# Reordering the last routing step: rank matmul, final LayerNorm, token count and weight conversions in the DONE body

A Trainium2 kernel in raw Bass, reviewed for correctness before it was run.

## The reference

~~~python
import numpy as np
import jax
import jax.numpy as jnp
def _softmax(x, axis=-1):
    return jax.nn.softmax(x, axis=axis)
def _gelu(x):
    return jax.nn.gelu(x, approximate=True)
def _silu(x):
    return jax.nn.silu(x)
def _sigmoid(x):
    return jax.nn.sigmoid(x)
def _layernorm(x, axis=-1, eps=1e-05):
    m = jnp.mean(x, axis=axis, keepdims=True)
    v = jnp.var(x, axis=axis, keepdims=True)
    return (x - m) / jnp.sqrt(v + eps)
def _scatter_add(tgt, idx, src, axis=0):
    return tgt.at[idx].add(src)
def _segment_sum(src, seg, n):
    return jax.ops.segment_sum(src, seg, n)
kernel_name = 'mk_xattn_ffn_d1_seqx_r4_d72ffb'
def setup_inputs(seed: int=0):
    np.random.seed(seed)
    _w = jnp.asarray
    def _rec_inputs():
        import jax
        import jax.numpy as jnp
        _rk = jax.random.key(seed)
        x = -0.000125 + 0.9999 * jax.random.normal(jax.random.fold_in(_rk, 1), (8, 112, 512), jnp.float32)
        _lenS = 112 - jax.random.randint(jax.random.fold_in(_rk, 7), (8,), 0, max(1, 112 // 4) + 1, jnp.int32)
        _lenS2 = 375 - jax.random.randint(jax.random.fold_in(_rk, 8), (8,), 0, max(1, 375 // 4) + 1, jnp.int32)
        _ctx_2048P = jax.random.normal(jax.random.fold_in(_rk, 11), (8, 16, 512), jnp.float32)
        _ctx_2048c = jax.random.dirichlet(jax.random.fold_in(_rk, 511), 0.3 * jnp.ones((16,), jnp.float32), (8, 375))
        _ctx_2048t = jnp.einsum('bsk,bkd->bsd', _ctx_2048c, _ctx_2048P)
        _ctx_2048t = _ctx_2048t * jax.lax.rsqrt(jnp.mean(jnp.square(_ctx_2048t)) + 1e-12) * 0.953939
        ctx_2048 = 1.72703e-05 + 1.00003 * (_ctx_2048t + 0.3 * jax.random.normal(jax.random.fold_in(_rk, 611), (8, 375, 512), jnp.float32))
        return (x, ctx_2048)
    x, ctx_2048 = _rec_inputs()
    def _L0_xattn_setup():
        import jax, jax.numpy as jnp
        import numpy as np
        DIM = 512
        NH = 16
        HD = DIM // NH
        EPS = 1e-06
        IMG_LEN = 257
        def rms_norm(x, w, eps=EPS):
            xf = x.astype(jnp.float32)
            y = xf * jax.lax.rsqrt(jnp.mean(xf * xf, axis=-1, keepdims=True) + eps)
            return y.astype(x.dtype) * w
        def linear(x, w, b):
            return jnp.einsum('blc,oc->blo', x, w) + b
        def attention(q, k, v):
            scale = 1.0 / jnp.sqrt(jnp.asarray(HD, q.dtype))
            scores = jnp.einsum('bqhd,bkhd->bhqk', q, k) * scale
            probs = jax.nn.softmax(scores, axis=-1)
            return jnp.einsum('bhqk,bkhd->bqhd', probs, v)
        key = jax.random.key(seed)
        ks = jax.random.split(key, 12)
        B, L = (2, 2048)
        s = 0.02
        inp = {'x': jax.random.normal(ks[0], (B, L, DIM), jnp.float32), 'context': jax.random.normal(ks[1], (B, 769, DIM), jnp.float32), 'q_w': jax.random.normal(ks[2], (DIM, DIM), jnp.float32) * s, 'q_b': jnp.zeros((DIM,), jnp.float32), 'k_w': jax.random.normal(ks[3], (DIM, DIM), jnp.float32) * s, 'k_b': jnp.zeros((DIM,), jnp.float32), 'v_w': jax.random.normal(ks[4], (DIM, DIM), jnp.float32) * s, 'v_b': jnp.zeros((DIM,), jnp.float32), 'k_img_w': jax.random.normal(ks[5], (DIM, DIM), jnp.float32) * s, 'k_img_b': jnp.zeros((DIM,), jnp.float32), 'v_img_w': jax.random.normal(ks[6], (DIM, DIM), jnp.float32) * s, 'v_img_b': jnp.zeros((DIM,), jnp.float32), 'o_w': jax.random.normal(ks[7], (DIM, DIM), jnp.float32) * s, 'o_b': jnp.zeros((DIM,), jnp.float32), 'norm_q_w': jnp.ones((DIM,), jnp.float32), 'norm_k_w': jnp.ones((DIM,), jnp.float32), 'norm_k_img_w': jnp.ones((DIM,), jnp.float32)}
        return inp
    _L0_xattn_all = _L0_xattn_setup()
    _L0_xattn_in = {k: v for k, v in _L0_xattn_all.items() if k in ('q_w', 'q_b', 'k_w', 'k_b', 'v_w', 'v_b', 'k_img_w', 'k_img_b', 'v_img_w', 'v_img_b', 'o_w', 'o_b', 'norm_q_w', 'norm_k_w', 'norm_k_img_w')}
    del _L0_xattn_all
    def _L0_ffn_setup():
        import jax, jax.numpy as jnp
        import numpy as np
        B, S, D = (4, 256, 512)
        H = 1024
        NE = 8
        TOPK = 2
        key = jax.random.key(seed)
        ks = jax.random.split(key, 9)
        s = lambda fan_in: 1.0 / np.sqrt(fan_in)
        return {'x': jax.random.normal(ks[0], (B, S, D), dtype=jnp.float32), 'W1': jax.random.normal(ks[1], (NE, D, H), dtype=jnp.float32) * s(D), 'b1': jnp.zeros((NE, H), dtype=jnp.float32), 'W2': jax.random.normal(ks[2], (NE, H, H), dtype=jnp.float32) * s(H), 'b2': jnp.zeros((NE, H), dtype=jnp.float32), 'W3': jax.random.normal(ks[3], (NE, H, D), dtype=jnp.float32) * s(H), 'b3': jnp.zeros((NE, D), dtype=jnp.float32), 'Wg': jax.random.normal(ks[4], (D, NE), dtype=jnp.float32) * s(D), 'bg': jnp.zeros((NE,), dtype=jnp.float32)}
    _L0_ffn_all = _L0_ffn_setup()
    _L0_ffn_in = {k: v for k, v in _L0_ffn_all.items() if k in ('W1', 'b1', 'W2', 'b2', 'W3', 'b3', 'Wg', 'bg')}
    del _L0_ffn_all
    return {'x': x, 'ctx_2048': ctx_2048, 'L0_xattn_q_w': _L0_xattn_in['q_w'], 'L0_xattn_q_b': _L0_xattn_in['q_b'], 'L0_xattn_k_w': _L0_xattn_in['k_w'], 'L0_xattn_k_b': _L0_xattn_in['k_b'], 'L0_xattn_v_w': _L0_xattn_in['v_w'], 'L0_xattn_v_b': _L0_xattn_in['v_b'], 'L0_xattn_k_img_w': _L0_xattn_in['k_img_w'], 'L0_xattn_k_img_b': _L0_xattn_in['k_img_b'], 'L0_xattn_v_img_w': _L0_xattn_in['v_img_w'], 'L0_xattn_v_img_b': _L0_xattn_in['v_img_b'], 'L0_xattn_o_w': _L0_xattn_in['o_w'], 'L0_xattn_o_b': _L0_xattn_in['o_b'], 'L0_xattn_norm_q_w': _L0_xattn_in['norm_q_w'], 'L0_xattn_norm_k_w': _L0_xattn_in['norm_k_w'], 'L0_xattn_norm_k_img_w': _L0_xattn_in['norm_k_img_w'], 'L0_ffn_W1': _L0_ffn_in['W1'], 'L0_ffn_b1': _L0_ffn_in['b1'], 'L0_ffn_W2': _L0_ffn_in['W2'], 'L0_ffn_b2': _L0_ffn_in['b2'], 'L0_ffn_W3': _L0_ffn_in['W3'], 'L0_ffn_b3': _L0_ffn_in['b3'], 'L0_ffn_Wg': _L0_ffn_in['Wg'], 'L0_ffn_bg': _L0_ffn_in['bg']}
def reference(x, ctx_2048, L0_xattn_q_w, L0_xattn_q_b, L0_xattn_k_w, L0_xattn_k_b, L0_xattn_v_w, L0_xattn_v_b, L0_xattn_k_img_w, L0_xattn_k_img_b, L0_xattn_v_img_w, L0_xattn_v_img_b, L0_xattn_o_w, L0_xattn_o_b, L0_xattn_norm_q_w, L0_xattn_norm_k_w, L0_xattn_norm_k_img_w, L0_ffn_W1, L0_ffn_b1, L0_ffn_W2, L0_ffn_b2, L0_ffn_W3, L0_ffn_b3, L0_ffn_Wg, L0_ffn_bg):
    import jax
    import jax.numpy as jnp
    def _L0_xattn_ref(x, context, q_w, q_b, k_w, k_b, v_w, v_b, k_img_w, k_img_b, v_img_w, v_img_b, o_w, o_b, norm_q_w, norm_k_w, norm_k_img_w):
        import jax, jax.numpy as jnp
        import numpy as np
        DIM = 512
        NH = 16
        HD = DIM // NH
        EPS = 1e-06
        IMG_LEN = 257
        def rms_norm(x, w, eps=EPS):
            xf = x.astype(jnp.float32)
            y = xf * jax.lax.rsqrt(jnp.mean(xf * xf, axis=-1, keepdims=True) + eps)
            return y.astype(x.dtype) * w
        def linear(x, w, b):
            return jnp.einsum('blc,oc->blo', x, w) + b
        def attention(q, k, v):
            scale = 1.0 / jnp.sqrt(jnp.asarray(HD, q.dtype))
            scores = jnp.einsum('bqhd,bkhd->bhqk', q, k) * scale
            probs = jax.nn.softmax(scores, axis=-1)
            return jnp.einsum('bhqk,bkhd->bqhd', probs, v)
        B, L, _ = x.shape
        ctx_img = context[:, :IMG_LEN]
        ctx_txt = context[:, IMG_LEN:]
        q = rms_norm(linear(x, q_w, q_b), norm_q_w).reshape(B, L, NH, HD)
        k = rms_norm(linear(ctx_txt, k_w, k_b), norm_k_w).reshape(B, -1, NH, HD)
        v = linear(ctx_txt, v_w, v_b).reshape(B, -1, NH, HD)
        k_img = rms_norm(linear(ctx_img, k_img_w, k_img_b), norm_k_img_w).reshape(B, -1, NH, HD)
        v_img = linear(ctx_img, v_img_w, v_img_b).reshape(B, -1, NH, HD)
        img_x = attention(q, k_img, v_img)
        txt_x = attention(q, k, v)
        out = (txt_x + img_x).reshape(B, L, DIM)
        return linear(out, o_w, o_b)
    def _L0_ffn_ref(x, W1, b1, W2, b2, W3, b3, Wg, bg):
        import jax, jax.numpy as jnp
        import numpy as np
        B, S, D = (4, 256, 512)
        H = 1024
        NE = 8
        TOPK = 2
        gate_logits = jnp.einsum('bsd,dn->bsn', x, Wg) + bg
        gate_weights = jax.nn.softmax(gate_logits, axis=-1)
        topv, topi = jax.lax.top_k(gate_weights, TOPK)
        h = jax.nn.gelu(jnp.einsum('bsd,ndh->nbsh', x, W1) + b1[:, None, None, :], approximate=False)
        h = jax.nn.gelu(jnp.einsum('nbsh,nhf->nbsf', h, W2) + b2[:, None, None, :], approximate=False)
        eo = jnp.einsum('nbsf,nfd->nbsd', h, W3) + b3[:, None, None, :]
        comb = jnp.sum(jax.nn.one_hot(topi, NE, dtype=x.dtype) * topv[..., None], axis=-2)
        out = jnp.einsum('nbsd,bsn->bsd', eo, comb)
        return out
    x = x + _L0_xattn_ref(_layernorm(x, axis=-1), ctx_2048, L0_xattn_q_w, L0_xattn_q_b, L0_xattn_k_w, L0_xattn_k_b, L0_xattn_v_w, L0_xattn_v_b, L0_xattn_k_img_w, L0_xattn_k_img_b, L0_xattn_v_img_w, L0_xattn_v_img_b, L0_xattn_o_w, L0_xattn_o_b, L0_xattn_norm_q_w, L0_xattn_norm_k_w, L0_xattn_norm_k_img_w)
    x = x + _L0_ffn_ref(_layernorm(x, axis=-1), L0_ffn_W1, L0_ffn_b1, L0_ffn_W2, L0_ffn_b2, L0_ffn_W3, L0_ffn_b3, L0_ffn_Wg, L0_ffn_bg)
    return x
_drawn_inputs = setup_inputs
def setup_inputs(seed=0):
    import zlib
    import numpy as np
    out = dict(_drawn_inputs(seed))
    spreads = {'L0_xattn_q_b': (0.0, 0.455),
     'L0_xattn_k_b': (0.0, 0.8),
     'L0_xattn_v_b': (0.0, 0.1),
     'L0_xattn_k_img_b': (0.0, 0.8),
     'L0_xattn_v_img_b': (0.0, 0.1),
     'L0_xattn_o_b': (0.0, 0.1),
     'L0_xattn_norm_q_w': (1.0, 0.6),
     'L0_xattn_norm_k_w': (1.0, 0.6),
     'L0_xattn_norm_k_img_w': (1.0, 0.6),
     'L0_ffn_b1': (0.0, 0.445),
     'L0_ffn_b2': (0.0, 0.302),
     'L0_ffn_b3': (0.0, 0.1),
     'L0_ffn_bg': (0.0, 0.1)}
    factors = {}
    for name, (base, spread) in spreads.items():
        noise = np.random.default_rng([zlib.crc32(name.encode()), seed]).standard_normal(out[name].shape)
        drawn = base * np.exp(spread * noise) if base else spread * noise
        out[name] = jnp.asarray(drawn.astype(out[name].dtype))
    for name, factor in factors.items():
        out[name] = (out[name] * factor).astype(out[name].dtype)
    return out
~~~

## The kernel before

This version passed the check below.

Parts that the change does not touch are left out, as marked.

~~~python
from contextlib import ExitStack
import concourse.bass as bass
from concourse import mybir
F32 = mybir.dt.float32
F32R = mybir.dt.float32r
U32 = mybir.dt.uint32
I32 = mybir.dt.int32
ALU = mybir.AluOpType
ACT = mybir.ActivationFunctionType
AX = mybir.AxisListType
P = 128
B, L, D = 8, 112, 512
NC = D // P
NH, HD = 16, 32
IMG, KEYS = 257, 375
TXT = KEYS - IMG
IMGE = IMG + 1
KT = 3
TAIL = KEYS - 2 * P
KP = KEYS + 1
TOK = L + KEYS
E, H = 8, 1024
T = B * L
BLOCK = 256
STEP = P
OVER = -(-(T - BLOCK) // STEP)
MAX_BLOCKS = E + max(min(OVER * m, m + (2 * T - m * (BLOCK + 1)) // STEP) for m in range(1, 2 * T // (BLOCK + 1) + 1))
ENTRIES = 24
REGION = 9 * P
ROW = 528
FAR = 4096
PIECE = 2048
PIECES = 8
LN_EPS, RMS_EPS = 1e-5, 1e-6
WQ, WKI, WK, WVI, WV, WO = range(6)
V_QB, V_KB, V_KIB, V_VB, V_VIB, V_NQ, V_NK, V_NKI = range(8)
BIG = ("k0", "k1", "kt", "o", "qt", "k2", "k3", "v0", "v1", "v2")
FILL = {0: [("k0", 0, 4)], 1: [("k1", 0, 4)], 2: [("kt", 0, 2)], 3: [("kt", 2, 4)], 4: [("o", 0, 2), ("kx", 0, 1)],
# ... lines 39 to 41 left out
EVACUATE_AT = {1: ["k0"], 2: ["k1"], 4: ["kt"], 5: ["xT"], 8: ["qt"], 9: ["k2"], 12: ["v0"], 13: ["rb"], 14: ["v1"]}
CHUNKS = [range(0, 4), range(4, 8)] + [range(8 + 2 * i, 10 + 2 * i) for i in range(4)]
KEYS_AT = {14: (1, 0), 0: (2, -1), 1: (3, -1)}
ORDER = (WQ, WK, WKI, WVI, WV)
BIG_FIRST = ("qt", "kt", "k0", "k1", "k2", "k3", "v0", "v1", "v2")
OUT_HIGH_AT = {1: 0, 2: 1, 8: 2, 9: 3}
OUT_LOW_AT = {2: 0, 3: 1, 9: 2, 10: 3}
KEYS_HIGH_AT = {1: 1, 5: 2, 8: 3}
KEYS_LOW_AT = {2: 1, 6: 2, 10: 3}
SQUARES_AT = {1: "k0", 2: "k1", 5: "kx", 9: "k2", 10: "k3"}
LAG = 2
FIRST, LAST, DONE = 0, B - 1, B
BUSY_AT = {LAST: {h: 2 for h in range(1, 16)}, DONE: {0: 2, 1: 2, 2: 4, 6: 2, 12: 2, 15: 8}}
LOGITS_AT = lambda b: 13 if b == LAST else 15
def tile_use(name, b):
    i = BIG.index(name)
    o = BIG.index("o")
    each = len(BIG)
    if b < FIRST:
        g = BIG_FIRST.index(name)
    elif b == FIRST:
        g = (each - 1) * (b - FIRST + 1) + i - (i > o)
# ... lines 64 to 66 left out
PARTS = (slice(0, IMGE), slice(IMG, KEYS))
FILLS = BLOCK // P
def cross_attention_moe(nc, x, ctxT, ctx_last, wT, vecs, o_b, wg, bg, experts, b12, b3, out):
    with ExitStack() as ctx:
        def sb(name, shape, dt=F32):
            return ctx.enter_context(nc.sbuf_tensor(name, shape, dt))
        def psum(name, shape):
            return ctx.enter_context(nc.psum_tensor(name, shape, F32))
        def sem(name):
            return ctx.enter_context(nc.semaphore(name))
        slots_d = nc.dram_tensor("slots_d", (E * REGION, ROW), F32).ap()
        rows_out = out.rearrange("b l d -> (b l) d")
        vlast_d = nc.dram_tensor("vlast_d", (B, D), F32).ap()
# ... lines 80 to 167 left out
        EH = [w2[:, i * PIECE:(i + 1) * PIECE] for i in range(4)]
        EL = [w2[:, (4 + i) * PIECE:(5 + i) * PIECE] for i in range(4)]
# ... lines 170 to 181 left out
        S = {n: sem(n) for n in (
# ... lines 183 to 216 left out
        def _(sp):
# ... lines 218 to 249 left out
            for e in range(E):
                sp.dma_start(slots_d[e * REGION:e * REGION + BLOCK, :].rearrange("(p r) d -> p r d", p=P),
                             rows[:, 1, :].unsqueeze(1).to_broadcast([P, FILLS, ROW])).then_inc(S["zero_stored"], 16)
            def body(b, p):
                if has_heads(b):
# ... lines 255 to 267 left out
                if fixed(b, LAST):
                    sp.wait_ge(S["pv_ready"], NC * LAST)
                    sp.wait_ge(S["cl_done"], 2 * B)
                    sp.wait_ge(S["k_done"], NC * B)
                    for pc in range(3):
                        sp.dma_start(raw[pc], experts[0, pc]).then_inc(raw_in[pc], 16)
                if has_tail(b):
                    taken(sp, "o", b)
                    sp.dma_start(out[b - 1], x1[0:L, :]).then_inc(S["x1_stored"], 16)
                if has_heads(b):
                    if has_tail(b):
# ... lines 279 to 282 left out
            sp.dma_start(raw[3], experts[0, 3]).then_inc(raw_in[3], 16)
            sp.wait_ge(scattered[0], 32 * (B // 2))
            sp.wait_ge(scattered[1], 32 * (B // 2))
            sp.dma_start(xs, slots_d[0:BLOCK, :].rearrange("(t p) d -> p t d", p=P)).then_inc(S["xs_in"], 16)
            sp.wait_ge(S["slots_done"], 1)
# ... lines 288 to 320 left out
        def _(pool):
# ... lines 322 to 328 left out
            pool.wait_ge(S["consts"], 2)
            pool.tensor_copy(rows[:, 1, D:D + 1].bitcast(U32), far[:, :]).then_inc(S["zeroed"], 1)
            def rstd(b_count, mv, ve, rs, tag):
                pool.wait_ge(S[tag + "_mv"], b_count)
                pool.tensor_tensor(ve[0:L, :], mv[0:L, 1:2], lneps[0:L, :], ALU.add).then_inc(S[tag + "_var"], 1)
                pool.wait_ge(S[tag + "_var"], b_count)
                pool.tensor_tensor(rs[0:L, :], ve[0:L, :], mhalf[0:L, 0:1], ALU.pow).then_inc(S[tag + "_rstd"], 1)
            def square(name, b, p):
# ... lines 337 to 344 left out
                else:
                    c = int(name[1])
                    to, of = sq[:, c, L:L + IMG], kn[1 - p][:, c, 0:IMG]
                pool.tensor_tensor(to, of, of, ALU.mult).then_inc(S["squares"], 1)
            def split_keys(b, p, c):
                pool.wait_ge(S["k_done"], NC * b + c + 1)
# ... lines 351 to 365 left out
            def fill_region(e):
# ... lines 367 to 369 left out
                for t in range(FILLS):
                    pool.indirect_dma_start(
                        out=slots_d, out_offset=bass.IndirectOffsetOnAxis(ap=fillu[:, t, e:e + 1], axis=0),
                        in_=rows[:, 0, :], in_offset=None).then_inc(S["filled"], 16)
            def add_block(j):
                tiles_of = range(2 if j < E else 1)
# ... lines 376 to 387 left out
                for t in tiles_of:
                    pool.indirect_dma_start(
                        out=sofar_out[:, t, :], out_offset=None, in_=rows_out,
                        in_offset=bass.IndirectOffsetOnAxis(ap=tok[:, t:t + 1], axis=0),
                        bounds_check=T - 1, oob_is_err=False).then_inc(S["gathered"], 16)
                if j < E:
                    fill_region(j)
                for t in tiles_of:
                    pool.wait_ge(S["row_done"], rows_before + t + 1)
                    pool.indirect_dma_start(
                        out=rows_out, out_offset=bass.IndirectOffsetOnAxis(ap=tok[:, t:t + 1], axis=0),
                        in_=ys[:, t, :], in_offset=None, bounds_check=T - 1, oob_is_err=False).then_inc(S["added"], 16)
            def add_overflow(j, used):
                with pool.If(used > j):
                    add_block(j)
                    if j + 1 < MAX_BLOCKS:
                        add_overflow(j + 1, used)
            def count(r):
                pool.wait_ge(S["rank_ready"], r + 1)
                pool.tensor_tensor(sofar[0:L, :], sofar[0:L, :], msk[0:L, :], ALU.add).then_inc(S["g_sofar"], 1)
            def scatter(r):
                pool.wait_ge(S["lg_max"], r + 1)
                pool.tensor_copy(rows[0:L, r % 2, D:D + 1].bitcast(U32), ids[0:L, r:r + 1]).then_inc(S["id_set"], 1)
                if r < LAST:
                    count(r)
                pool.wait_ge(S["id_set"], r + 1)
                pool.wait_ge(S["slotu_done"], r + 1)
                for c in range(2):
                    pool.indirect_dma_start(
                        out=slots_d, out_offset=bass.IndirectOffsetOnAxis(ap=slotu[0:L, r % 2, c:c + 1], axis=0),
                        in_=rows[0:L, r % 2, :], in_offset=None).then_inc(scattered[r % 2], 16)
                if r == LAST:
                    count(r)
            def rms_power(b):
                pool.wait_ge(S["ms_read"], b + 2)
                pool.tensor_tensor(rr[:, :], msb[:, :], mhalf[:, :], ALU.pow).then_inc(S["r_done"], 1)
            def first():
                rstd(1, mv1, ve1, rs1, "ln1")
                pool.wait_ge(S["c_in"], 16)
                for i in range(2):
                    pool.tensor_copy(c_part(cH)[i], cr[:, :, PARTS[i]]).then_inc(S[("ch0_done", "ch1_done")[i]], 1)
                pool.dma_start(obr[:, :], o_b.rearrange("(a d) -> a d", a=1).partition_broadcast(P)).then_inc(S["small_in"], 16)
# ... lines 430 to 439 left out
            def body(b, p):
                for h in range(NH):
# ... lines 442 to 451 left out
                    if h == (0 if fixed(b, DONE) else 3) and has_tail(b):
                        if fixed(b, FIRST + 1):
                            pool.wait_ge(S["small_in"], 64)
                        pool.wait_ge(S["xr_in"], 16 * b)
                        pool.tensor_tensor(xr[0:L, :], xr[0:L, :], obr[0:L, :], ALU.add).then_inc(S["xr_ob"], 1)
                    if h == (8 if fixed(b, DONE) else 4) and has_route(b):
                        if fixed(b, FIRST + 2):
# ... lines 459 to 477 left out
            scatter(LAST)
            pool.wait_ge(scattered[0], 32 * (B // 2))
            pool.memset(rows[:, 0, :], 0.0).then_inc(S["zeroed"], 1)
            pool.wait_ge(S["zeroed"], 2)
            pool.tensor_copy(rows[:, 0, D:D + 1].bitcast(U32), far[:, :]).then_inc(S["zeroed"], 1)
            pool.wait_ge(S["x1_stored"], 16 * B)
            pool.wait_ge(S["slots_done"], 1)
# ... lines 485 to 489 left out
        def _(act):
# ... lines 491 to 496 left out
            def evacuate(name, b, p):
# ... lines 498 to 502 left out
                if name == "rb":
                    act.wait_ge(S["rb_mm"], b + 2)
                    if not fixed(b, -1):
                        act.wait_ge(S["k_done"], NC * (b + 1))
                    act.activation(rms[:, :], pvb[:, 0:TOK], ACT.Copy).then_inc(S["rb_read"], 1)
                    return
                bank, cnt = tile_use(name, b)
                act.wait_ge(tile_ready[bank], cnt + 1)
                if name in ("v0", "v1", "v2"):
                    t = int(name[1])
                    rows = P if t < 2 else TAIL
                    act.activation(vn[1 - p][0:rows, t, :], tiles[0:rows, bank, :], ACT.Copy).then_inc(tile_free[bank], 1)
                if name in ("qt", "kt"):
                    rows = L if name == "qt" else TXT
                    act.activation(xn[0:rows, :], tiles[0:rows, bank, :], ACT.Copy).then_inc(tile_free[bank], 1)
                if name in ("k0", "k1", "k2", "k3"):
                    c = int(name[1])
# ... lines 520 to 541 left out
            def gate_exp(r):
                act.wait_ge(S["lg_max"], r + 1)
                act.activation(ex[0:L, :], lg[0:L, :], ACT.Exp, bias=lmax[0:L, :], accum_out=gsum[0:L, :]).then_inc(S["g_exp"], 1)
            def convert(use, slot):
                act.wait_ge(raw_in[slot], 16 * (use + 1))
                act.activation(EH[slot], raw[slot], ACT.Copy).then_inc(S["eh_done"], 1)
# ... lines 548 to 570 left out
            def body(b, p):
                for h in range(NH):
# ... lines 573 to 592 left out
                    if h == 12 and has_tail(b):
                        act.wait_ge(S["gate_in"], b)
                        act.activation(xt, pvb[:, 0:NC * L].rearrange("p (c q) -> p c q", c=NC), ACT.Copy).then_inc(S["xt_done"], 1)
                    if h % 4 == 0 and has_heads(b):
                        weigh(b, p, h)
                    if h == 0 and has_route(b) and not fixed(b, DONE):
                        gate_exp(b - 2)
                    if h == 15 and fixed(b, LAST):
                        gate_exp(b - 1)
                    if fixed(b, DONE) and h == 3:
                        for pc in range(3):
                            convert(0, pc)
                    if fixed(b, FIRST) and h == 1:
                        act.wait_ge(S["vlast_mm"], 1)
                        act.activation(vlast, pvb[0:B, :], ACT.Copy).then_inc(S["vlast_sb"], 1)
                        act.wait_ge(S["vbias_done"], 1)
            first()
            bodies(body)
            gate_exp(LAST)
            def split_input(j, n):
                act.wait_ge(S["xT_ready"], j + 1)
# ... lines 614 to 645 left out
        def _(dve):
# ... lines 647 to 649 left out
            dve.memset(kn[0][:, :, KEYS:KP], 0.0)
            dve.tensor_scalar(ident[:, :], iota[:, :], pidx[:, 0:1], None, ALU.is_equal).then_inc(S["nq_done"], 1)
            dve.wait_ge(S["nq_done"], 1)
            dve.tensor_scalar(sofar[:, :], iota[:, 0:E], float(REGION), ident[:, 0:1], ALU.mult, ALU.mult)
            dve.tensor_scalar(ids[:, :], iota[:, 0:B], float(L), pidx[:, 0:1], ALU.mult, ALU.add)
            dve.tensor_scalar(upper[:, :], iota[:, :], pidx[:, 0:1], None, ALU.is_gt).then_inc(S["nq_done"], 1)
            dve.wait_ge(S["vec_in"], 16)
            dve.tensor_scalar(nq[:, :], vec[:, V_NQ, :], float(HD) ** -0.5, None, ALU.mult).then_inc(S["nq_done"], 1)
            dve.tensor_tensor(vbias[:, :], vec[:, V_VB, :], vec[:, V_VIB, :], ALU.add).then_inc(S["vbias_done"], 1)
            def split_ctx_low(n, i):
                dve.wait_ge(S[("ch0_done", "ch1_done")[i]], n)
                dve.tensor_tensor(c_part(cL)[i], cr[:, :, PARTS[i]], c_part(cH)[i].bitcast(F32), ALU.subtract).then_inc(S["cl_done"], 1)
            def ln_stats(count, src, st, mv, tag):
                dve.bn_stats(st[0:L, :], src[0:L, :]).then_inc(S[tag + "_stats"], 1)
                dve.wait_ge(S[tag + "_stats"], count)
                dve.sem_inc(S["aggr"], 1)
                dve.bn_aggr(mv[0:L, :], st[0:L, :]).then_inc(S[tag + "_mv"], 1)
            def ln_apply(count, dst, src, mv, rs, tag, done):
                dve.wait_ge(S[tag + "_rstd"], count)
                dve.tensor_scalar(dst, src[0:L, :], mv[0:L, 0:1], rs[0:L, 0:1], ALU.subtract, ALU.mult).then_inc(S[done], 1)
            def split_weights(i, k):
                dve.wait_ge(S["wh_done"], 2 * i + k + 1)
# ... lines 672 to 676 left out
            def normalise_keys(p, c):
                k = kn[p][:, c, :]
                dve.scalar_tensor_tensor(k[:, 0:IMG], k[:, 0:IMG], vec[:, V_NKI, c:c + 1], rms[:, L:L + IMG], ALU.mult, ALU.mult)
                dve.scalar_tensor_tensor(k[:, IMG:KEYS], k[:, IMG:KEYS], vec[:, V_NK, c:c + 1], rms[:, L + IMG:TOK],
                                         ALU.mult, ALU.mult).then_inc(S["k_done"], 1)
            def take_o(b):
                bank, cnt = tile_use("o", b)
# ... lines 684 to 686 left out
                dve.wait_ge(S["xr_ob"], b)
                dve.tensor_tensor(x1[0:L, :], tiles[0:L, bank, :], xr[0:L, :], ALU.add).then_inc(tile_free[bank], 1)
            def take_x(b):
                dve.wait_ge(S["xh_done"], b + 2)
                dve.tensor_tensor(xs2[:, 1, :, :], pvb[:, 0:NC * L].rearrange("p (c q) -> p c q", c=NC),
                                  xs2[:, 0, :, :].bitcast(F32), ALU.subtract).then_inc(S["xT_read"], 1)
            def take_q(b, p):
                dve.wait_ge(S["q_mm"], b + 2)
                dve.tensor_tensor(qn[:, 1 - p, :, :], pvb[:, 0:NC * L].rearrange("p (c q) -> p c q", c=NC),
                                  vec[:, V_QB, :].unsqueeze(2).to_broadcast([P, NC, L]), ALU.add).then_inc(S["q_read"], 1)
            def take_kx(b, p):
                dve.wait_ge(S["kx_mm"], b + 2)
                dve.tensor_tensor(kn[1 - p][:, :, IMG:KEYS], pvb[:, 0:NC * TXT].rearrange("p (c k) -> p c k", c=NC),
                                  vec[:, V_KB, :].unsqueeze(2).to_broadcast([P, NC, TXT]), ALU.add).then_inc(S["kx_read"], 1)
            def take_ms(b):
                dve.wait_ge(S["ms_mm"], b + 2)
                dve.tensor_scalar(msb[:, :], pvb[:, 0:4], 1.0 / D, RMS_EPS, ALU.mult, ALU.add).then_inc(S["ms_read"], 1)
            def normalise_queries(b, p):
                dve.wait_ge(S["rb_read"], b + 2)
# ... lines 706 to 709 left out
            def add_squares(b, i):
                dve.wait_ge(S["squares"], (NC + 2) * (b + 2) - 1 + i)
                dve.tensor_tensor(sq[:, i, :], sq[:, i, :], sq[:, i + 2, :], ALU.add).then_inc(S["sum_a"], 1)
            def add_sums(b):
                dve.wait_ge(S["sum_a"], 2 * (b + 2))
                dve.tensor_tensor(sq[:, 0, :], sq[:, 0, :], sq[:, 1, :], ALU.add).then_inc(S["sum_b"], 1)
            def split_keys_low(b, p, c):
                dve.wait_ge(S["kh_done"], NC * b + c + 1)
# ... lines 718 to 721 left out
            def maxima(b, g, i):
                dve.wait_ge(S["s_ready"], NC * b + g + 1)
                of = nmax[0:L, g % 2, 2 * i:2 * i + 2, :]
                dve.tensor_reduce(of[:, :, 0], scores[0:L, 2 * i:2 * i + 2, 0:IMG], AX.X, ALU.max, negate=True)
                dve.tensor_reduce(of[:, :, 1], scores[0:L, 2 * i:2 * i + 2, IMG:KEYS], AX.X, ALU.max, negate=True).then_inc(S["max_done"], 1)
            def invert_sums(b, h):
                dve.wait_ge(S["exp_done"], NH * b + h + 1)
# ... lines 729 to 731 left out
                dve.tensor_scalar(probs[0:L, s, IMG:KEYS], probs[0:L, s, IMG:KEYS], rsum[0:L, g, s, 1:2], None,
                                  ALU.mult).then_inc(S["normal_txt"], 1)
            def attended(b, g):
                dve.wait_ge(S["pv_ready"], NC * b + g + 1)
                dve.tensor_scalar(af[:, :], pvb[:, 0:L], vbias[:, g:g + 1], None, ALU.add).then_inc(S["a_done"], 1)
            def attended_low(b, g):
                dve.wait_ge(S["ah_done"], NC * b + g + 1)
                dve.tensor_tensor(a2[:, 1, g, :], af[:, :], a2[:, 0, g, :].bitcast(F32), ALU.subtract).then_inc(S["al_done"], 1)
            def convert(q, slot):
                dve.wait_ge(S["eh_done"], q + 1)
                dve.tensor_tensor(EL[slot], raw[slot], EH[slot].bitcast(F32), ALU.subtract).then_inc(S["el_done"], 1)
            bc = lambda ap, shape: ap.to_broadcast(shape)
            def gate_weights(r):
                dve.wait_ge(S["g_exp"], r + 1)
                dve.reciprocal(grec[0:L, :], gsum[0:L, :]).then_inc(S["g_inv"], 1)
                dve.wait_ge(S["g_inv"], r + 1)
                dve.tensor_scalar(weights_of(r % 2), ex[0:L, :], grec[0:L, 0:1], None, ALU.mult).then_inc(S["g_weights"], 1)
                dve.wait_ge(S["g_weights"], r + 1)
                dve.max(top[0:L, :], weights_of(r % 2)).then_inc(S["g_top"], 1)
            def gate_choice(r):
# ... lines 752 to 755 left out
                dve.wait_ge(S["g_index"], r + 1)
                dve.tensor_tensor(sel[0:L], bc(tif[0:L, :].unsqueeze(2), [L, 2, E]), bc(iota[0:L, 0:E].unsqueeze(1), [L, 2, E]),
                                  ALU.is_equal).then_inc(S["g_sel"], 1)
                dve.wait_ge(S["g_sel"], r + 1)
                if r:
                    dve.wait_ge(S["g_sofar"], r)
                dve.tensor_tensor(msk[0:L, :], sel[0:L, 0, :], sel[0:L, 1, :], ALU.add).then_inc(S["g_mask"], 1)
            def gate_slots(r):
                dve.wait_ge(S["rank_ready"], r + 1)
                dve.tensor_tensor(pick[0:L], bc(pvb[0:L, 0:E].unsqueeze(1), [L, 2, E]), sel[0:L], ALU.mult).then_inc(S["rank_read"], 1)
                dve.wait_ge(S["rank_read"], r + 1)
                dve.tensor_reduce(slotf[0:L, :], pick[0:L], AX.X, ALU.add).then_inc(S["slot_sum"], 1)
                dve.wait_ge(S["slot_sum"], r + 1)
                dve.tensor_copy(slotu[0:L, r % 2, :], slotf[0:L, :]).then_inc(S["slotu_done"], 1)
            def table_constants():
                number8 = iota[:, 0:E]
                dve.tensor_tensor(notbelow, bc(number8.unsqueeze(2), [P, E, E]), bc(number8.unsqueeze(1), [P, E, E]), ALU.is_ge)
                number = iota[:, 0:ENTRIES]
                dve.tensor_scalar(over, number, float(E), None, ALU.subtract)
                dve.scalar_tensor_tensor(main, number, float(E), number, ALU.is_lt, ALU.mult)
                dve.tensor_scalar(rowf, number, float(STEP), float(BLOCK - E * STEP), ALU.mult, ALU.add).then_inc(S["table"], 1)
                dve.wait_ge(S["table"], 1)
                dve.scalar_tensor_tensor(blocks, number, float(E), rowf, ALU.is_ge, ALU.mult)
# ... lines 779 to 818 left out
            def body(b, p):
                for h in range(NH):
# ... lines 821 to 852 left out
                    if h == 5 and has_prep(b):
                        take_kx(b, p)
                        take_x(b)
                    if h == 6 and has_tail(b):
                        take_o(b)
                        dve.wait_ge(tile_free[tile_use("o", b)[0]], tile_use("o", b)[1] + 1)
                        ln_stats(b, x1, st2, mv2, "ln2")
                    if h == 9 and has_prep(b):
                        take_q(b, p)
                    if h == 8 and has_tail(b):
                        if b > 2:
                            dve.wait_ge(scattered[1 - p], 32 * ((b - 1) // 2))
                        ln_apply(b, rows[0:L, 1 - p, 0:D], x1, mv2, rs2, "ln2", "xg_done")
                        if fixed(b, DONE):
                            dve.tensor_scalar(nrs[0:L, :], rs2[0:L, :], -1.0, None, ALU.mult).then_inc(S["rstd_neg"], 1)
                    if h == 11 and has_prep(b):
                        take_ms(b)
                    if h == 12 and has_prep(b + 1):
                        dve.wait_ge(S["x_in"], 16 * (b + 3))
                        ln_stats(b + 3, xb, st1, mv1, "ln1")
                    if h == 13 and has_prep(b):
                        normalise_queries(b, p)
                        normalise_keys(1 - p, 0)
                    if h == LOGITS_AT(b) and has_tail(b):
                        dve.wait_ge(S["gate_ready"], b)
                        if fixed(b, DONE):
                            dve.wait_ge(S["rstd_neg"], 1)
                            dve.scalar_tensor_tensor(lg[0:L, :], wsum[0:L, :], mv2[0:L, 0:1], pvb[0:L, 0:E], ALU.mult, ALU.subtract).then_inc(S["raw_lg"], 1)
                            dve.wait_ge(S["raw_lg"], 1)
                            dve.scalar_tensor_tensor(lg[0:L, :], lg[0:L, :], nrs[0:L, 0:1], bgr[0:L, :], ALU.mult, ALU.add).then_inc(S["lg_done"], 1)
                        else:
                            dve.tensor_tensor(lg[0:L, :], pvb[0:L, 0:E], bgr[0:L, :], ALU.add).then_inc(S["lg_done"], 1)
                        dve.wait_ge(S["lg_done"], b)
                        dve.tensor_reduce(lmax[0:L, :], lg[0:L, :], AX.X, ALU.max, negate=True).then_inc(S["lg_max"], 1)
                    if h == 15 and has_prep(b + 1):
                        ln_apply(b + 3, xb[0:L, :], xb, mv1, rs1, "ln1", "xn_done")
                        split_ctx_low(b + 3, 0)
                    if h == (0 if fixed(b, DONE) else 1) and has_route(b):
                        gate_weights(b - 2)
                    if h == (1 if fixed(b, DONE) else 2) and has_route(b):
                        gate_choice(b - 2)
                    if h == (7 if fixed(b, DONE) else 3) and has_route(b):
                        gate_slots(b - 2)
                    if h == 1 and fixed(b, DONE):
                        table_constants()
                        dve.wait_ge(S["wsum_mm"], 1)
                        dve.tensor_copy(wsum[0:L, :], scores[0:L, 0, 0:E]).then_inc(S["wsum_done"], 1)
                    if h == 0 and fixed(b, FIRST):
                        dve.wait_ge(S["small_in"], 64)
                        dve.wait_ge(S["zero_stored"], 16 * E)
            first()
            bodies(body)
            gate_weights(LAST)
            gate_choice(LAST)
            gate_slots(LAST)
            convert(0, 0)
            steps = [2]
            def after(ins):
                steps[0] += 1
                ins.then_inc(S["table"], 1)
                dve.wait_ge(S["table"], steps[0])
            dve.wait_ge(S["table"], 2)
            dve.wait_ge(S["count_ready"], 1)
            dve.tensor_tensor(fillm, ptb[:, 0:E], steps_at[:, :, 0], ALU.max)
            after(dve.tensor_tensor(begun, bc(ptb[:, 0:E].unsqueeze(2), [P, E, OVER]), steps_at, ALU.is_gt))
# ... lines 918 to 928 left out
            after(dve.scalar_tensor_tensor(rowf[0:1, :], begins[0:1, :], -float(STEP), rowf[0:1, :], ALU.mult, ALU.add))
            dve.tensor_copy(rowi[0:1, :], rowf[0:1, :])
            after(dve.tensor_scalar(ebf[0:1, MAX_BLOCKS + 1:MAX_BLOCKS + 2], ends[0:1, E - 1:E], float(E), None, ALU.add))
            dve.tensor_copy(ebi[0:1, :], ebf[0:1, :]).then_inc(S["slots_done"], 1)
            def split_input(j, n):
                for i in range(2):
                    dve.wait_ge(S["xTh_done"], 2 * j + i + 1)
                    dve.tensor_tensor(xTL[:, 2 * i:2 * i + 2, 0:n], xTb[:, i, :].rearrange("p (c n) -> p c n", n=BLOCK)[:, :, 0:n],
                                      xTH[:, 2 * i:2 * i + 2, 0:n].bitcast(F32), ALU.subtract).then_inc(S["xTl_done"], 1)
            convert(1, 1)
            dve.sem_inc(S["hl_done"], 4)
            dve.sem_inc(S["y_sb"], 1)
            split_input(0, BLOCK)
            convert(2, 2)
            def expert_block(j, n, rows_done):
                for pc in range(PIECES):
                    if pc < 6:
                        for m in CHUNKS[pc]:
                            lay, c = m // 8, m % 8
# ... lines 948 to 952 left out
                    if pc == PIECES - 1:
                        dve.wait_ge(S["y_piece"], 2 * j + 2)
                        dve.wait_ge(S["b3_in"], 16 * (j + 1))
                        dve.tensor_tensor(ys[:, 0:n // P, :], yb[:, 0:n // P, :], b3s[:, :].unsqueeze(1).to_broadcast([P, n // P, D]), ALU.add).then_inc(S["y_sb"], 1)
                        dve.wait_ge(S["gathered"], 16 * rows_done + 16 * (n // P))
                        dve.wait_ge(S["y_sb"], j + 2)
                        for t in range(n // P):
                            dve.scalar_tensor_tensor(ys[:, t, :], ys[:, t, :], share[:, t:t + 1], sofar_out[:, t, :],
                                                     ALU.mult, ALU.add).then_inc(S["row_done"], 1)
                    if pc == 0:
                        convert(PIECES * j + 3, 3)
# ... lines 964 to 974 left out
        def _(pe):
            def three(out, wh, wl, xh, xl, start, stop):
                pe.matmul(out, wh, xh, start=start, stop=False)
                pe.matmul(out, wh, xl, start=False, stop=False)
                return pe.matmul(out, wl, xh, start=False, stop=stop)
            def stage(name, lo, hi, b, p):
                n = b + 1
                if name in ("xT", "kx", "q"):
# ... lines 983 to 986 left out
                    else:
# ... lines 988 to 991 left out
                        if name == "kx" and has_route(b):
                            pe.wait_ge(S["rank_read"], b - 1)
                        taken(pe, "qt" if name == "q" else "kt", b)
                        if has_heads(b):
# ... lines 996 to 1083 left out
            def attend(b, p, g):
# ... lines 1085 to 1091 left out
                if g == 0 and has_route(b) and not has_prep(b):
                    pe.wait_ge(S["rank_read"], b - 1)
                if g == (2 if fixed(b, LAST) else 3) and has_tail(b):
                    pe.wait_ge(S["lg_done"], b)
# ... lines 1096 to 1098 left out
                    for i in range(4):
                        h = 4 * g + i
                        mm = pe.matmul(pvb[HD * i:HD * i + HD, 0:L], vn[p][0:rows, t, HD * h:HD * h + HD],
                                       probT[0:rows, h % 8, t, :], start=(t == 0), stop=(t == KT - 1))
                mm.then_inc(S["pv_ready"], 1)
            def keep_busy(bank, n):
                spare = wH(WV)
                for _ in range(n):
                    pe.matmul(tiles[:, bank, :], spare[:, 0:P], spare[:, 0:512], start=True, stop=True)
            def rank(r):
                pe.wait_ge(S["g_mask"], r + 1)
                if r:
                    pe.wait_ge(S["g_sofar"], r)
                pe.matmul(pvb[0:L, 0:E], upper[0:L, 0:L], msk[0:L, :], start=True, stop=False)
                pe.matmul(pvb[0:L, 0:E], ones[0:L, 0:L], sofar[0:L, :], start=False, stop=True).then_inc(S["rank_ready"], 1)
            def body(b, p):
                for h in range(NH):
                    if h % 4 == 0 and has_heads(b):
                        score(b, p, h // 4)
                    if h < LAG:
                        if has_tail(b):
                            transpose(b - 1, NH - LAG + h)
                    elif has_heads(b):
                        transpose(b, h - LAG)
# ... lines 1123 to 1126 left out
                    if h == 12 and has_tail(b):
                        if fixed(b, DONE):
                            bank, cnt = tile_use("o", DONE)
                            pe.wait_ge(tile_free[bank], cnt + 1)
                        else:
                            pe.wait_ge(S["xg_done"], b)
                        pe.wait_ge(S["a_done"], NC * b + 2 * has_heads(b))
                        if has_prep(b):
                            pe.wait_ge(S["ms_read"], b + 2)
                        if fixed(b, DONE):
                            pe.wait_ge(S["rank_read"], b - 1)
                        of = x1[0:L, :] if fixed(b, DONE) else rows[0:L, 1 - p, 0:D]
                        for c in range(NC):
                            mm = pe.transpose(pvb[:, c * L:(c + 1) * L], of[:, c * P:(c + 1) * P], ident[0:L, 0:L])
                        mm.then_inc(S["gate_in"], 1)
                    if h == LOGITS_AT(b) and has_tail(b):
                        pe.wait_ge(S["xt_done"], b)
                        pe.wait_ge(S["a_done"], NC * b + (2 if fixed(b, LAST) else 3) * has_heads(b))
                        for c in range(NC):
                            mm = pe.matmul(pvb[0:L, 0:E], xt[:, c, :], wgs[:, c, :], start=(c == 0), stop=(c == NC - 1))
                        mm.then_inc(S["gate_ready"], 1)
                    if h == (6 if fixed(b, DONE) else 3) and has_route(b):
                        pe.wait_ge(S["a_done"], NC * b)
                        rank(b - 2)
                    if h == 0 and fixed(b, FIRST):
                        values_of_last_image_keys()
                    if fixed(b, DONE) and h == 0:
                        stage("o", 0, 3, b, p)
                    for name, lo, hi in FILL[h]:
                        if has(name, b) and not (fixed(b, DONE) and hi < NC):
                            stage(name, lo, hi, b, p)
                    if fixed(b, LAST) and h == 1:
                        bank, cnt = tile_use("o", DONE)
                        pe.wait_ge(tile_free[bank], cnt)
                    if fixed(b, DONE) and h == 0:
                        taken(pe, "o", LAST)
                        for c in range(NC):
                            mm = pe.matmul(scores[0:L, 0, 0:E], ones[:, 0:L], wgs[:, c, :], start=(c == 0), stop=(c == NC - 1))
                        mm.then_inc(S["wsum_mm"], 1)
                    if b in BUSY_AT and h in BUSY_AT[b]:
                        keep_busy(tile_use("o", DONE if fixed(b, LAST) else LAST)[0], BUSY_AT[b][h])
                    if h == 0 and fixed(b, FIRST):
                        pe.wait_ge(S["small_in"], 64)
                    if h == 15 and fixed(b, FIRST):
                        pe.wait_ge(S["ol_done"], NC)
            def values_of_last_image_keys():
# ... lines 1173 to 1196 left out
                stage("v1", 0, 2, -1, 1)
                stage("ms", 0, 1, -1, 1)
                stage("v1", 2, NC, -1, 1)
                stage("rb", 0, 1, -1, 1)
                pe.wait_ge(S["wl_done"], 10)
                stage("v2", 0, NC, -1, 1)
            first()
            bodies(body)
            pe.wait_ge(S["lg_done"], B)
            rank(LAST)
            pe.wait_ge(S["g_sofar"], B)
            pe.matmul(ptb[:, 0:E], ones[0:L, :], sofar[0:L, :], start=True, stop=True).then_inc(S["count_ready"], 1)
            keep_busy(tile_use("o", LAST)[0], 24)
            pe.wait_ge(S["slots_done"], 1)
            def turn(j, n):
                pe.wait_ge(S["xs_in"], 16 * (j + 1))
                pe.wait_ge(S["xTl_done"], 2 * j)
                for c in range(NC):
                    for t in range(n // P):
                        mm = pe.transpose(xTb[:, c // 2, (c % 2) * BLOCK + t * P:(c % 2) * BLOCK + (t + 1) * P],
                                          xs[:, t, c * P:(c + 1) * P], ident[:, :])
# ... lines 1218 to 1261 left out
def kernel(**inputs):
# ... lines 1263 to 1293 left out
    for i, v in enumerate(ins):
        v = _np.ascontiguousarray(v)
        arrays[f"in_{i}_dram"] = v
        args.append(nc.dram_tensor(f"in_{i}_dram", v.shape, _mybir.dt.from_np(v.dtype), kind="ExternalInput").ap())
    args.append(nc.dram_tensor("out_0_dram", (B, L, D), _mybir.dt.float32, kind="ExternalOutput").ap())
# ... lines 1299 to 1302 left out
~~~

## The change

The change shortens the dependent chain at the end of attention, before the experts can start. The rank matmul of the last-but-one batch goes to an idle bank of `scores` so it can run at head step 2. In the DONE body the normalised rows are written after the logits, because the logits there come straight from `x1`. The final per-expert count is formed on the tensor engine from `sofar` plus `msk` instead of waiting for a Pool add, and some weight conversions and filler matmuls move out of the way.

~~~diff
--- before.py
+++ after.py
@@ -50,9 +50,9 @@
 KEYS_LOW_AT = {2: 1, 6: 2, 10: 3}
 SQUARES_AT = {1: "k0", 2: "k1", 5: "kx", 9: "k2", 10: "k3"}
 LAG = 2
 FIRST, LAST, DONE = 0, B - 1, B
-BUSY_AT = {LAST: {h: 2 for h in range(1, 16)}, DONE: {0: 2, 1: 2, 2: 4, 6: 2, 12: 2, 15: 8}}
+BUSY_AT = {LAST: {h: 2 for h in range(1, 16)}, DONE: {6: 2, 15: 10}}
 LOGITS_AT = lambda b: 13 if b == LAST else 15
 def tile_use(name, b):
     i = BIG.index(name)
     o = BIG.index("o")
@@ -401,24 +401,20 @@
                 with pool.If(used > j):
                     add_block(j)
                     if j + 1 < MAX_BLOCKS:
                         add_overflow(j + 1, used)
-            def count(r):
-                pool.wait_ge(S["rank_ready"], r + 1)
-                pool.tensor_tensor(sofar[0:L, :], sofar[0:L, :], msk[0:L, :], ALU.add).then_inc(S["g_sofar"], 1)
             def scatter(r):
                 pool.wait_ge(S["lg_max"], r + 1)
                 pool.tensor_copy(rows[0:L, r % 2, D:D + 1].bitcast(U32), ids[0:L, r:r + 1]).then_inc(S["id_set"], 1)
                 if r < LAST:
-                    count(r)
+                    pool.wait_ge(S["rank_ready"], r + 1)
+                    pool.tensor_tensor(sofar[0:L, :], sofar[0:L, :], msk[0:L, :], ALU.add).then_inc(S["g_sofar"], 1)
                 pool.wait_ge(S["id_set"], r + 1)
                 pool.wait_ge(S["slotu_done"], r + 1)
                 for c in range(2):
                     pool.indirect_dma_start(
                         out=slots_d, out_offset=bass.IndirectOffsetOnAxis(ap=slotu[0:L, r % 2, c:c + 1], axis=0),
                         in_=rows[0:L, r % 2, :], in_offset=None).then_inc(scattered[r % 2], 16)
-                if r == LAST:
-                    count(r)
             def rms_power(b):
                 pool.wait_ge(S["ms_read"], b + 2)
                 pool.tensor_tensor(rr[:, :], msb[:, :], mhalf[:, :], ALU.pow).then_inc(S["r_done"], 1)
             def first():
@@ -599,10 +595,12 @@
                         gate_exp(b - 2)
                     if h == 15 and fixed(b, LAST):
                         gate_exp(b - 1)
                     if fixed(b, DONE) and h == 3:
-                        for pc in range(3):
-                            convert(0, pc)
+                        convert(0, 0)
+                        convert(0, 1)
+                    if fixed(b, DONE) and h == 15:
+                        convert(0, 2)
                     if fixed(b, FIRST) and h == 1:
                         act.wait_ge(S["vlast_mm"], 1)
                         act.activation(vlast, pvb[0:B, :], ACT.Copy).then_inc(S["vlast_sb"], 1)
                         act.wait_ge(S["vbias_done"], 1)
@@ -761,9 +759,10 @@
                     dve.wait_ge(S["g_sofar"], r)
                 dve.tensor_tensor(msk[0:L, :], sel[0:L, 0, :], sel[0:L, 1, :], ALU.add).then_inc(S["g_mask"], 1)
             def gate_slots(r):
                 dve.wait_ge(S["rank_ready"], r + 1)
-                dve.tensor_tensor(pick[0:L], bc(pvb[0:L, 0:E].unsqueeze(1), [L, 2, E]), sel[0:L], ALU.mult).then_inc(S["rank_read"], 1)
+                ranks = scores[0:L, 1, 0:E] if r == LAST - 1 else pvb[0:L, 0:E]
+                dve.tensor_tensor(pick[0:L], bc(ranks.unsqueeze(1), [L, 2, E]), sel[0:L], ALU.mult).then_inc(S["rank_read"], 1)
                 dve.wait_ge(S["rank_read"], r + 1)
                 dve.tensor_reduce(slotf[0:L, :], pick[0:L], AX.X, ALU.add).then_inc(S["slot_sum"], 1)
                 dve.wait_ge(S["slot_sum"], r + 1)
                 dve.tensor_copy(slotu[0:L, r % 2, :], slotf[0:L, :]).then_inc(S["slotu_done"], 1)
@@ -858,14 +857,15 @@
                         dve.wait_ge(tile_free[tile_use("o", b)[0]], tile_use("o", b)[1] + 1)
                         ln_stats(b, x1, st2, mv2, "ln2")
                     if h == 9 and has_prep(b):
                         take_q(b, p)
-                    if h == 8 and has_tail(b):
+                    if h == 8 and fixed(b, DONE):
+                        dve.wait_ge(S["ln2_rstd"], b)
+                        dve.tensor_scalar(nrs[0:L, :], rs2[0:L, :], -1.0, None, ALU.mult).then_inc(S["rstd_neg"], 1)
+                    if h == 8 and has_tail(b) and not fixed(b, DONE):
                         if b > 2:
                             dve.wait_ge(scattered[1 - p], 32 * ((b - 1) // 2))
                         ln_apply(b, rows[0:L, 1 - p, 0:D], x1, mv2, rs2, "ln2", "xg_done")
-                        if fixed(b, DONE):
-                            dve.tensor_scalar(nrs[0:L, :], rs2[0:L, :], -1.0, None, ALU.mult).then_inc(S["rstd_neg"], 1)
                     if h == 11 and has_prep(b):
                         take_ms(b)
                     if h == 12 and has_prep(b + 1):
                         dve.wait_ge(S["x_in"], 16 * (b + 3))
@@ -883,19 +883,23 @@
                         else:
                             dve.tensor_tensor(lg[0:L, :], pvb[0:L, 0:E], bgr[0:L, :], ALU.add).then_inc(S["lg_done"], 1)
                         dve.wait_ge(S["lg_done"], b)
                         dve.tensor_reduce(lmax[0:L, :], lg[0:L, :], AX.X, ALU.max, negate=True).then_inc(S["lg_max"], 1)
+                        if fixed(b, DONE):
+                            dve.wait_ge(scattered[1 - p], 32 * ((b - 1) // 2))
+                            ln_apply(b, rows[0:L, 1 - p, 0:D], x1, mv2, rs2, "ln2", "xg_done")
                     if h == 15 and has_prep(b + 1):
                         ln_apply(b + 3, xb[0:L, :], xb, mv1, rs1, "ln1", "xn_done")
                         split_ctx_low(b + 3, 0)
                     if h == (0 if fixed(b, DONE) else 1) and has_route(b):
                         gate_weights(b - 2)
                     if h == (1 if fixed(b, DONE) else 2) and has_route(b):
                         gate_choice(b - 2)
-                    if h == (7 if fixed(b, DONE) else 3) and has_route(b):
+                    if h == 3 and has_route(b):
                         gate_slots(b - 2)
                     if h == 1 and fixed(b, DONE):
                         table_constants()
+                    if h == 7 and fixed(b, DONE):
                         dve.wait_ge(S["wsum_mm"], 1)
                         dve.tensor_copy(wsum[0:L, :], scores[0:L, 0, 0:E]).then_inc(S["wsum_done"], 1)
                     if h == 0 and fixed(b, FIRST):
                         dve.wait_ge(S["small_in"], 64)
@@ -904,9 +908,8 @@
             bodies(body)
             gate_weights(LAST)
             gate_choice(LAST)
             gate_slots(LAST)
-            convert(0, 0)
             steps = [2]
             def after(ins):
                 steps[0] += 1
                 ins.then_inc(S["table"], 1)
@@ -934,8 +937,9 @@
                 for i in range(2):
                     dve.wait_ge(S["xTh_done"], 2 * j + i + 1)
                     dve.tensor_tensor(xTL[:, 2 * i:2 * i + 2, 0:n], xTb[:, i, :].rearrange("p (c n) -> p c n", n=BLOCK)[:, :, 0:n],
                                       xTH[:, 2 * i:2 * i + 2, 0:n].bitcast(F32), ALU.subtract).then_inc(S["xTl_done"], 1)
+            convert(0, 0)
             convert(1, 1)
             dve.sem_inc(S["hl_done"], 4)
             dve.sem_inc(S["y_sb"], 1)
             split_input(0, BLOCK)
@@ -1104,14 +1108,14 @@
             def keep_busy(bank, n):
                 spare = wH(WV)
                 for _ in range(n):
                     pe.matmul(tiles[:, bank, :], spare[:, 0:P], spare[:, 0:512], start=True, stop=True)
-            def rank(r):
+            def rank(r, of):
                 pe.wait_ge(S["g_mask"], r + 1)
                 if r:
                     pe.wait_ge(S["g_sofar"], r)
-                pe.matmul(pvb[0:L, 0:E], upper[0:L, 0:L], msk[0:L, :], start=True, stop=False)
-                pe.matmul(pvb[0:L, 0:E], ones[0:L, 0:L], sofar[0:L, :], start=False, stop=True).then_inc(S["rank_ready"], 1)
+                pe.matmul(of, upper[0:L, 0:L], msk[0:L, :], start=True, stop=False)
+                pe.matmul(of, ones[0:L, 0:L], sofar[0:L, :], start=False, stop=True).then_inc(S["rank_ready"], 1)
             def body(b, p):
                 for h in range(NH):
                     if h % 4 == 0 and has_heads(b):
                         score(b, p, h // 4)
@@ -1132,10 +1136,8 @@
                             pe.wait_ge(S["xg_done"], b)
                         pe.wait_ge(S["a_done"], NC * b + 2 * has_heads(b))
                         if has_prep(b):
                             pe.wait_ge(S["ms_read"], b + 2)
-                        if fixed(b, DONE):
-                            pe.wait_ge(S["rank_read"], b - 1)
                         of = x1[0:L, :] if fixed(b, DONE) else rows[0:L, 1 - p, 0:D]
                         for c in range(NC):
                             mm = pe.transpose(pvb[:, c * L:(c + 1) * L], of[:, c * P:(c + 1) * P], ident[0:L, 0:L])
                         mm.then_inc(S["gate_in"], 1)
@@ -1144,23 +1146,26 @@
                         pe.wait_ge(S["a_done"], NC * b + (2 if fixed(b, LAST) else 3) * has_heads(b))
                         for c in range(NC):
                             mm = pe.matmul(pvb[0:L, 0:E], xt[:, c, :], wgs[:, c, :], start=(c == 0), stop=(c == NC - 1))
                         mm.then_inc(S["gate_ready"], 1)
-                    if h == (6 if fixed(b, DONE) else 3) and has_route(b):
+                    if h == 3 and has_route(b) and not fixed(b, DONE):
                         pe.wait_ge(S["a_done"], NC * b)
-                        rank(b - 2)
+                        rank(b - 2, pvb[0:L, 0:E])
                     if h == 0 and fixed(b, FIRST):
                         values_of_last_image_keys()
-                    if fixed(b, DONE) and h == 0:
-                        stage("o", 0, 3, b, p)
+                    if fixed(b, DONE) and h < 3:
+                        stage("o", h, h + 1, b, p)
+                    if fixed(b, DONE) and h == 2:
+                        rank(b - 2, scores[0:L, 1, 0:E])
                     for name, lo, hi in FILL[h]:
                         if has(name, b) and not (fixed(b, DONE) and hi < NC):
                             stage(name, lo, hi, b, p)
                     if fixed(b, LAST) and h == 1:
                         bank, cnt = tile_use("o", DONE)
                         pe.wait_ge(tile_free[bank], cnt)
                     if fixed(b, DONE) and h == 0:
                         taken(pe, "o", LAST)
+                    if fixed(b, DONE) and h == 5:
                         for c in range(NC):
                             mm = pe.matmul(scores[0:L, 0, 0:E], ones[:, 0:L], wgs[:, c, :], start=(c == 0), stop=(c == NC - 1))
                         mm.then_inc(S["wsum_mm"], 1)
                     if b in BUSY_AT and h in BUSY_AT[b]:
@@ -1202,11 +1207,11 @@
                 stage("v2", 0, NC, -1, 1)
             first()
             bodies(body)
             pe.wait_ge(S["lg_done"], B)
-            rank(LAST)
-            pe.wait_ge(S["g_sofar"], B)
-            pe.matmul(ptb[:, 0:E], ones[0:L, :], sofar[0:L, :], start=True, stop=True).then_inc(S["count_ready"], 1)
+            rank(LAST, pvb[0:L, 0:E])
+            pe.matmul(ptb[:, 0:E], ones[0:L, :], sofar[0:L, :], start=True, stop=False)
+            pe.matmul(ptb[:, 0:E], ones[0:L, :], msk[0:L, :], start=False, stop=True).then_inc(S["count_ready"], 1)
             keep_busy(tile_use("o", LAST)[0], 24)
             pe.wait_ge(S["slots_done"], 1)
             def turn(j, n):
                 pe.wait_ge(S["xs_in"], 16 * (j + 1))
~~~

## The check

The check is the build for the chip, then a run in the instruction-level simulator with its race detector on. The run must end, and the outputs must be finite and agree with the reference within bounds. The ways it can end:

A. it passes
B. a data race: two accesses to the same memory (SBUF, PSUM or DRAM) that nothing orders, a PSUM bank conflict among them
C. a semaphore race: a wait that different increments can meet, or an increment or clear that is not ordered with a wait and can change what the wait sees
D. deadlock or hang: instructions wait on each other for ever, whether the build finds the cycle, the simulator stops, or the run times out
E. NaN or inf turns up in an output or on the way
F. wrong values: finite, but they differ from the reference by more than the check allows
G. a read of memory that was never written or still holds another tile's data, or an access out of bounds
H. the build refuses the kernel: no space, an operand or instruction that the hardware rules do not allow, or a check of the builder such as low-precision accumulation
I. the chip stops the program with an error

## The review, before the run

Names: b = DONE = 8, p = 0, r = LAST = 7, so the row buffer is `rows[:, 1, :]`.

**`rows[:, 1, :]`, the riskiest buffer.** Two engines write it. DVE writes columns 0:512 through `ln_apply` and the gate weights through `weights_of(r % 2)`, and Pool writes column 512 with `pool.tensor_copy(rows[0:L, r % 2, D:D + 1].bitcast(U32), ...)`. One reader is the indirect DMA in `scatter(r)`, which takes the whole row, column 512 included, and signals `scattered[r % 2]`. Buffer 1 is used by r = 1, 3, 5, 7, so these writes for r = 7 must follow the DMAs of `scatter(5)`, when `scattered[1]` reaches 96.

- DVE write: `dve.wait_ge(scattered[1 - p], 32 * ((b - 1) // 2))` waits for 32 * 3 = 96 and still stands before `ln_apply`. Safe.
- Pool write: `scatter(LAST)` waits only on `S["lg_max"]` >= 8 before the id copy. In the old order DVE did the `scattered` wait and `ln_apply` at h == 8 and raised `lg_max` at h == 15, so `lg_max` carried the DMA's completion to Pool.
- In the new order the `tensor_reduce` raises `lg_max` first, and the `scattered[1]` wait comes after it. Pool can pass `lg_max` >= 8 with nothing showing that the `scatter(5)` DMAs have finished reading.
- Other paths were sought. LAST's DVE wait is on `scattered[0]`. Pool's own wait on `scattered[0]` comes after the copy. SP's waits for 128 come at the end. `slotu_done` is waited only after the copy.
- Pool issued those DMAs itself, but issuing is not completion; the Trainium skill's page on DMA gives the completion semaphore as the ordering.

In time the gap is most of a body, so values would come out right. By happens-before it is an unordered write after read.

**DMA of r = 7 reading `ln_apply`'s output.** It is issued after `slotu_done` >= 8, which DVE raises after `ln_apply`. Safe.

**`scores` bank 1.** PE writes the rank of r = 6 at DONE h == 2, after the transposes of heads 14 and 15 at h = 0 and 1. Those need normalised probabilities, so every exp and maximum read of `scores` is finished. DVE reads bank 1 after `rank_ready` >= 7. The `wsum` matmuls at h == 5 use bank 0, and DVE copies them at h == 7 after `wsum_mm`. No bank is shared.

**`pvb`.** With that rank gone from `pvb`, the dropped `rank_read` wait at h == 12 is not needed. The last reader is `attended(LAST, 3)`, and PE waits for `a_done` >= 32. `rank(LAST, ...)` follows `lg_done` >= 8. Safe.

**Counts.** `g_sofar` now ends at 7. `gate_choice(7)` and `rank(7)` each wait for 7, and the visible wait for 8 is removed. `sofar + msk` by two accumulating matmuls equals the old sum in small whole numbers. `msk` has no later visible writer. `eh_done` still rises in slot order, and DVE's `convert` calls run 0, 1, 2.

**Deadlock.** `rank(6)` needs `g_mask` 7 (DVE h == 1) and `g_sofar` 6 (Pool in LAST). `gate_slots(6)` at h == 3 needs PE h == 2. The DVE wait for 96 needs only `scatter(5)`, issued in LAST. No cycle.

**DVE read after write.** `wsum` at h == 7 and `nrs` at h == 8 precede the wait on `rstd_neg`, which covers both. `mv2` and `rs2` are covered by `ln2_rstd`.

**`stage("o", h, h + 1)`.** Chunks 0 to 2 are issued once each, as before in one call; the last chunk stays in `FILL`. The body of `stage` is hidden, but it already takes partial ranges.

**Slots.** `slotu[:, 1, :]` for r = 7 is written after the DVE wait for 96. Safe.

Least trust: the id copy in `scatter(LAST)`, whose guard `lg_max` no longer follows the wait on `scattered[1]`.

A 0.19, B 0.70, C 0.02, D 0.04, E 0.01, F 0.02, G 0.01, H 0.01, I 0.00

Forecast: B

## The result

The version failed with a data race.

~~~text
RaceCondition: Single-core race (core 0)
WRITE(rows) without proper synchronization with prior op READ(rows) that updates scattered1 to 96, but this WRITE only waited on scattered1 >= 64. The prior op is SDMA packets on SWDGE queue 0 (qPoolDynamic) engines 0,1,2,3,4,5,6,7,8,9,10,11,12,13,14,15 (#15 on engine 0).
Prior Instruction I-1006 :  PL DMACopy out=[dt.float32@slots_d_set:[[528, 9216], [1, 528]]] in=[dt.float32@rows_set+528:[[1056, 112], [1, 528]], dt.uint32@slotu_set+3:[[4, 112], [1, 1]], R[Pool_last_index_1004]] queue=qPoolDynamic mode=Copy oob_is_err=True cce_op=AluOpType.bypass single_packet=False ant_dge_precooked=False  update:S[scattered1]+=16
Current Instruction I-1044 :  PL TensorCopy wait:S[lg_max]>=8 out=[dt.uint32@rows_set+1040:[[1056, 112], [1, 1]]] in=[dt.float32@ids_set+7:[[8, 112], [1, 1]]]  update:S[id_set]++1
~~~

## The repair

A later version passed the same check. Against the failing version:

~~~diff
--- before.py
+++ after.py
@@ -398,18 +398,20 @@
                         out=rows_out, out_offset=bass.IndirectOffsetOnAxis(ap=tok[:, t:t + 1], axis=0),
                         in_=ys[:, t, :], in_offset=None, bounds_check=T - 1, oob_is_err=False).then_inc(S["added"], 16)
             def add_overflow(j, used):
                 with pool.If(used > j):
                     add_block(j)
                     if j + 1 < MAX_BLOCKS:
                         add_overflow(j + 1, used)
             def scatter(r):
                 pool.wait_ge(S["lg_max"], r + 1)
+                if r == LAST:
+                    pool.wait_ge(scattered[r % 2], 32 * (r // 2))
                 pool.tensor_copy(rows[0:L, r % 2, D:D + 1].bitcast(U32), ids[0:L, r:r + 1]).then_inc(S["id_set"], 1)
                 if r < LAST:
                     pool.wait_ge(S["rank_ready"], r + 1)
                     pool.tensor_tensor(sofar[0:L, :], sofar[0:L, :], msk[0:L, :], ALU.add).then_inc(S["g_sofar"], 1)
                 pool.wait_ge(S["id_set"], r + 1)
                 pool.wait_ge(S["slotu_done"], r + 1)
                 for c in range(2):
                     pool.indirect_dma_start(
                         out=slots_d, out_offset=bass.IndirectOffsetOnAxis(ap=slotu[0:L, r % 2, c:c + 1], axis=0),
~~~

## Why

**The buffer.** `rows[:, 1, :]` is read by the indirect DMAs of odd `r` and rewritten two rounds later. DVE rewrites columns 0 to 511 through `ln_apply` and the gate weights through `weights_of(r % 2)`. Pool rewrites column 512 with `pool.tensor_copy(rows[0:L, r % 2, D:D + 1].bitcast(U32), ids[0:L, r:r + 1])`. These writes must follow the completion of the previous DMAs from that half.

**Matching the message.** The write is at `rows_set+1040`, which is 528 + 512: half 1, column `D`. Its source is `ids_set+7`, so it is the id copy of `scatter(LAST)`, `r` = 7. The read starts at `rows_set+528` and takes offsets from `slotu_set+3`, so it is the `c` = 1 DMA of an odd `r`. Each odd round adds 32 to `scattered[1]`: `r` = 1 makes 32, `r` = 3 makes 64, and `r` = 5 makes 96. The DMA that "updates scattered1 to 96" is therefore the second one of `scatter(5)`.

**How the order was lost.** In `scatter(LAST)` Pool's only wait before the copy is `pool.wait_ge(S["lg_max"], r + 1)`, here 8. Of `scattered[1]`, that wait proves only what DVE had seen before it raised `lg_max`.

In the old DONE body DVE waited on `scattered[1 - p]` at h == 8 for 32 * (7 // 2) = 96. It raised `lg_max` at h == 15, so the value 8 carried the 96 to Pool.

The change moved that wait and `ln_apply` behind `dve.tensor_reduce(lmax[0:L, :], ...).then_inc(S["lg_max"], 1)`. Now `lg_max` reaches 8 before DVE asks for 96. The last wait of DVE on `scattered[1]` in front of it is that of body 6, for 32 * (5 // 2) = 64. Body 7 waits on `scattered[0]`. This is the 64 in the message. Pool issued the DMAs itself, but program order does not show that they have finished reading.

**The repair.** For `r == LAST`, Pool now waits itself: `pool.wait_ge(scattered[r % 2], 32 * (r // 2))`, which is `scattered[1]` >= 96. That is the full count of the DMAs of rounds 1, 3 and 5. Round 7 has not been issued yet, so no later increment can stand in for a missing one. The wait cannot block for ever, because those DMAs were issued earlier in Pool's own stream.

It is a real cure: the write waits for the completion of both reads, not only of the one reported. The condition `if r == LAST` suffices because in bodies 3 to 7 DVE still does the `scattered` wait and `ln_apply` at h == 8, before `lg_max`; rounds 0 and 1, of bodies 1 and 2, have no earlier scatter from their half.

The repair changes nothing else, and that version passed. The rank in `scores[0:L, 1, 0:E]`, the count from `sofar` and `msk`, the moved conversions, the split `stage("o", h, h + 1)` and the new `BUSY_AT` therefore have no part in the fault. DVE's own wait for 96 stays needed for `ln_apply`. Moving it in front of the `tensor_reduce` should also restore the order, at the price of putting it back ahead of `lg_max`; not run.

**Not settled.** No run shows whether the copy ever overlapped the reads in time, or what the output values of the failing version were.

## On a chip

In principle yes: a late read by the DMA of round 5 could pick up ids of batch 7 in column 512, and the tokens of batch 5 would then carry wrong ids. That issuing a DMA is not completion, and that only the full semaphore count is, rests on the Trainium skill's page on DMA. Whether the DMA could really run that late on a chip is not shown.

## The review in hindsight

The review named the race exactly: the id copy in `scatter(LAST)` against the DMAs of `scatter(5)`. The deciding step was to ask what `lg_max` >= 8 had carried in the old order, and to notice that "the `tensor_reduce` raises `lg_max` first, and the `scattered[1]` wait comes after it". It then went through the other paths to Pool and found none that arrives before the copy. The message confirms this with its 64 against 96.

One sentence claims more than the printed lines hold: "In time the gap is most of a body, so values would come out right." The call sites of `scatter` in the Pool body are left out. `slotu_done` >= 6, raised by `gate_slots(5)` at h == 3 of the LAST body, bounds only how early the DMAs can start, not how late they finish. The forecast did not depend on it.

## What to carry to other kernels

A wait on a semaphore that one engine alone raises also carries the waits that engine passed before the increment, including waits on other semaphores. When a wait is moved behind an increment, list all engines that wait on that increment and check what each of them relied on through it. A buffer written in parts by two engines needs the completion of its previous reader shown to both. A DMA issued by the same engine is no exception, because issuing it does not show that it has finished.
